# A change to a kernel

A Trainium2 kernel in Tile for eight cores. Each change is traced through the code before it is run; then its result is given, and at the end why.

## The inputs

From the reference program:

~~~python
kernel_name = 'mk_perceiver_d1_seqx_r8_4dff60'
~~~

The reference program's inputs, by name, type and shape, before any split over the cores:

~~~text
x: bfloat16 [64, 64, 128]
ctx_1024: bfloat16 [64, 128, 128]
L0_xattn_Wq: bfloat16 [128, 128]
L0_xattn_bq: bfloat16 [128]
L0_xattn_Wk: bfloat16 [128, 128]
L0_xattn_bk: bfloat16 [128]
L0_xattn_Wv: bfloat16 [128, 128]
L0_xattn_bv: bfloat16 [128]
L0_xattn_Wo: bfloat16 [128, 128]
L0_xattn_bo: bfloat16 [128]
L0_xattn_gamma: bfloat16 [128]
L0_xattn_beta: bfloat16 [128]
L0_attn_Wq: bfloat16 [128, 128]
L0_attn_bq: bfloat16 [128]
L0_attn_Wk: bfloat16 [128, 128]
L0_attn_bk: bfloat16 [128]
L0_attn_Wv: bfloat16 [128, 128]
L0_attn_bv: bfloat16 [128]
L0_attn_Wo: bfloat16 [128, 128]
L0_attn_bo: bfloat16 [128]
L0_ffn_shared_w1: bfloat16 [512, 128]
L0_ffn_shared_w2: bfloat16 [128, 512]
L0_ffn_experts_w1: bfloat16 [8, 512, 128]
L0_ffn_experts_w2: bfloat16 [8, 128, 512]
L0_ffn_gate_w: bfloat16 [8, 128]
~~~

## The kernel

This version passes the check below. Parts that the changes do not touch are left out, as marked.

~~~python
import numpy as np
import ml_dtypes
from contextlib import ExitStack
import concourse.bass as bass
from concourse import mybir
BF = mybir.dt.bfloat16
F32 = mybir.dt.float32
ACT = mybir.ActivationFunctionType
OP = mybir.AluOpType
AX = mybir.AxisListType
def input_shard_spec():
    return {
        "x": (("core_a", "core_b", "hbm"), None, None),
        "ctx_1024": (("core_a", "core_b", "hbm"), None, None),
    }
LAT = {
    ("P", "D"): 190, ("P", "A"): 90, ("P", "P"): 0,
    ("D", "P"): 120, ("D", "A"): 130, ("D", "D"): 60, ("D", "G"): 150,
    ("A", "P"): 90, ("A", "D"): 110, ("A", "A"): 60, ("A", "G"): 150,
    ("G", "A"): 150, ("G", "D"): 150, ("G", "P"): 150, ("G", "G"): 60,
    ("X", "P"): 50, ("X", "A"): 50, ("X", "D"): 50, ("X", "G"): 50,
}
SOFT = 9000
FILL = 0.9
WARM = 5000
class Sched:
    def __init__(self, banks):
        self.ops = []
        self.writer = {}
        self.readers = {}
        self.banks = banks
    def op(self, eng, cost, fn, r="", w="", alloc=None, kind=None, bonus=0, mode=None, tab=None, at=None, alt=None, fix=0):
        r = r.split()
        w = w.split()
        i = len(self.ops)
        o = dict(i=i, eng=eng, cost=cost, fn=fn, r=r, w=w, alloc=alloc, kind=kind, bonus=bonus, mode=mode, tab=tab, at=at, alt=[(eng, cost, fn)] + (alt or []), fix=fix)
        deps = set()
        for n in r:
            if n not in self.writer:
                raise KeyError(n)
            deps |= set(self.writer[n])
        for n in w:
            self.writer.setdefault(n, [])
            if eng != "X" and n in r:
                deps |= set(self.readers.get(n, []))
                self.writer[n] = [i]
            else:
                self.writer[n] = self.writer[n] + [i]
        for n in r:
            if n not in w:
                self.readers.setdefault(n, []).append(i)
        deps.discard(i)
        o["deps"] = deps
        self.ops.append(o)
        return i
    def prepare(self):
# ... lines 57 to 63 left out
        for o in reversed(ops):
            best = 0
            for s in succ[o["i"]]:
                soft = "lastexp" in o["w"] and "lastexp" in ops[s]["r"]
                o["bonus"] = max(o["bonus"], ops[s]["bonus"] - (SOFT if soft else 0))
                best = max(best, prio[s] + LAT.get((o["eng"], ops[s]["eng"]), 0))
            prio[o["i"]] = best + o["cost"]
        self.users = users = {}
        for o in ops:
            for m in set(o["r"] + o["w"]):
                users.setdefault(m, []).append(o["i"])
        self.alloc_names = {o["alloc"] for o in ops if o["alloc"]}
    def run(self, noise, beta, f=1.0):
# ... lines 77 to 92 left out
        while rdy:
            cands = []
            for i, dep in rdy.items():
# ... lines 96 to 98 left out
                if o["alloc"]:
# ... lines 100 to 102 left out
                    bank = min(opts, key=lambda b: (bfree[b], b))
                    tb = max(tb, bfree[bank])
                pick = None
                for k, (e, c, _) in enumerate(o["alt"]):
                    t = tb
                    for pe, pend in dep:
                        t = max(t, pend + LAT.get((pe, e), 0))
                    for m in o["r"]:
                        if m in lastread and lastread[m][0] != e:
                            t = max(t, lastread[m][1] + 60)
                    if e != "X":
                        t = max(t, free[e])
                        if e == "P" and o["mode"] != pmode:
                            t += 100
# ... lines 117 to 122 left out
            lim = t0 + ops[i0]["alt"][k0][1]
            t, i, bank, eng, k = max((c for c in cands if c[3] == eng and c[0] <= lim), key=lambda c: (prio[c[1]] - beta * (c[0] - t0), -c[1]))
            o = ops[i]
            del rdy[i]
# ... lines 127 to 134 left out
            if o["alloc"]:
                owner[bank] = o["alloc"]
                bankof[o["alloc"]] = bank
            for m in set(o["r"] + o["w"]):
                if m in left:
                    if m in o["r"]:
                        lastread[m] = (eng, end[i])
                    left[m] -= 1
                    if left[m] == 0:
                        b = bankof[m]
                        owner[b] = None
                        bfree[b] = max(end[j] for j in users[m]) + 150
            order.append(i)
            for s in succ[i]:
# ... lines 149 to 154 left out
        for i in range(n):
            ops[i]["start"] = start[i]
            ops[i]["bank"] = bankof.get(ops[i]["alloc"])
            ops[i]["eng"], ops[i]["cost"], ops[i]["fn"] = ops[i]["alt"][chosen[i]]
        return max(end), [dict(ops[i]) for i in order]
    def search(self, iters):
        self.prepare()
# ... lines 162 to 166 left out
        for k in range(iters):
# ... lines 168 to 170 left out
            else:
                mask = rng.random(n) < 0.1
                nz, beta = cur + mask * rng.normal(0, 900, n), bb
                f = bf_
            r = self.run(nz, beta, f)
            if r and (best is None or r[0] <= best[0]):
                best = r
                cur, bb, bf_ = nz, beta, f
        print("SEARCH", bb, bf_)
        return best
def kernel(tc, ins, outs):
    nc = tc.nc
    out = outs[0]
    NP = 4
    SC = 8.0 ** -0.5
    SA = 128.0 ** -0.5
# ... lines 187 to 194 left out
    with ExitStack() as es:
        cp = es.enter_context(tc.tile_pool(name="const", bufs=1))
        pp = es.enter_context(tc.tile_pool(name="psum", bufs=1, space=bass.MemoryType.PSUM))
        tiles = {}
        def T(name, shape=None, dtype=BF):
            if name not in tiles:
                tiles[name] = cp.tile(shape, dtype, name=name)
            return tiles[name]
        P = {}
        banks = {"B0": "big", "B1": "big", "s0": "sm", "s1": "sm", "s2": "sm", "s3": "ep"}
        S = Sched(banks)
        def mm(o, l, r, start=True, stop=True, **k):
            nc.tensor.matmul(o, l, r, start=start, stop=stop, **k)
        V, A, G = nc.vector, nc.scalar, nc.gpsimd
        xs = [T(f"x{h}", [128, 2, 128]) for h in range(2)]
        cst = T("cst", [128, 388])
        ident = cst[:, 0:128]
        cen = cst[:, 128:256]
        cmask = cst[:, 256:384]
# ... lines 214 to 218 left out
        def arrive(t, name):
            S.op("X", 0, None, w=name, at=t)
# ... lines 221 to 224 left out
        sp_loads = [
            ("x0", xs[0][:], xr[:, 0:2], 2600, False),
            ("ctxT", T("ctxTall")[:], ins["ctx_1024"][:, :, :].rearrange("b s d -> (b s) d"), 4000, True),
            ("x1", xs[1][:], xr[:, 2:4], 4650, False),
            ("wvT", wvT[:], ins["L0_xattn_Wv"][:, :], 5000, True),
            ("wo", wo[:], ins["L0_xattn_Wo"][:, :], 5600, False),
            ("awq", awq[:], ins["L0_attn_Wq"][:, :], 6000, False),
            ("awk", awk[:], ins["L0_attn_Wk"][:, :], 6400, False),
            ("awv", awv[:], ins["L0_attn_Wv"][:, :], 6800, False),
            ("awoT", awoT[:], ins["L0_attn_Wo"][:, :], 7200, True),
        ]
        act_loads = [
            ("cst", cst[:], cst_d[:, :], 3000),
            ("wk", wk[:], ins["L0_xattn_Wk"][:, :], 4100),
            ("wq", wq[:], ins["L0_xattn_Wq"][:, :], 4300),
        ]
        w1T = {e: T("w1Tall", [128, 9, 512])[:, e] for e in range(9)}
        w2T = {e: T("w2Tall", [128, 4, 9, 128])[:, :, e] for e in range(9)}
        tl = [
            ("w1s", T("w1Tall")[:, 8], ins["L0_ffn_shared_w1"][:, :], 9500),
        ]
        for c in range(4):
            tl.append((f"w2s{c}", T("w2Tall")[:, c, 8], ins["L0_ffn_shared_w2"][:, c * 128 : (c + 1) * 128], 10000 + 500 * c))
        for g in range(2):
            tl.append((f"w1e{g}", T("w1Tall")[:, 4 * g : 4 * g + 4].rearrange("p e h -> p (e h)"), ins["L0_ffn_experts_w1"][4 * g : 4 * g + 4, :, :].rearrange("e h d -> (e h) d"), 14000 + 4000 * g))
            for c in range(4):
                tl.append((f"w2e{g}{c}", T("w2Tall")[:, c, 4 * g : 4 * g + 4].rearrange("p e d -> p (e d)"), ins["L0_ffn_experts_w2"][4 * g : 4 * g + 4, :, c * 128 : (c + 1) * 128].rearrange("e d f -> (e d) f"), 15000 + 4000 * g + 500 * c))
        def row(n):
            return ins[n][:].rearrange("(o d) -> o d", o=1)
        pool_loads = [(browA[0:1, :], row("L0_xattn_bq")), (browA[1:2, :], row("L0_xattn_bk"))]
        for i, n in enumerate(["L0_xattn_bv", "L0_xattn_bo", "L0_attn_bq", "L0_attn_bv", "L0_attn_bo", "L0_xattn_gamma", "L0_xattn_beta"]):
            pool_loads.append((browB[i : i + 1, :], row(n)))
        pool_loads.append((browB[7:15, :], ins["L0_ffn_gate_w"][:, :]))
        for n, t in [(l[0], l[3]) for l in sp_loads + act_loads + tl]:
            arrive(t, n)
        arrive(4000, "browA")
        arrive(7200, "browB")
        eps = T("eps", [128, 1], F32)
        mhalf = T("mhalf", [128, 2], F32)
        m4f = T("m4f", [128, 4], F32)
        colA = T("colA", [128, 2], F32)
        vx = [T(f"vx{h}", [128, 4, 16, 9]) for h in range(2)]
        zero = T("zero", [128, 512])
        S.op("D", 200, lambda: V.memset(zero[:], 0.0), w="zero", bonus=20000)
        warm = pp.tile([128, 512], F32, name="warm", tag="s3")
        def filler(n):
            while n > 0:
                k = min(n, 4)
                mm(warm[:, 0 : 128 * k], zero[:, 0:128], zero[:, 0 : 128 * k])
                n -= k
        S.op("P", 3400, lambda: filler(32), r="zero", w="warm", mode="f", bonus=20000)
        onec = T("onec", [128, 1])
        def f_memsets():
            V.memset(onec[:], 1.0)
            V.memset(eps[:], 1e-5)
            V.memset(mhalf[:], -0.5)
            for h in range(2):
                V.memset(vx[h][:, :, :, 8:9], 1.0)
        S.op("D", 300, f_memsets, w="eps vxo0 vxo1")
        S.op("D", 65, lambda: V.tensor_copy(m4f[:], cst[:, 384:388]), r="cst", w="m4f")
        def ps_name(n, dtype=F32):
            if "keep" in P:
                P[n] = P["keep"]
                return P[n]
            b = P["@" + n]
            shape = [128, 1024] if (banks[b] == "big" or dtype == BF) else [128, 512]
            P[n] = pp.tile(shape, dtype, name=n, tag=b)
            return P[n]
        def alloc(n, dtype=F32):
            return ps_name(n, dtype)
        HB = 8000
        def bonus(h):
            return HB if h == 0 else 0
        def stats(p, src, mv, key_in, key_out, b):
            st = T(f"st_{key_out}", [128, 6], F32)
            S.op("D", 202, lambda: V.bn_stats(st[:], src), r=key_in, w=f"st_{key_out}", bonus=b)
            S.op("D", 75, lambda: V.bn_aggr(mv, st[:]), r=f"st_{key_out}", w=key_out, bonus=b)
        xwT = {}
        def wtrans(n, src, b):
            def f():
                t = alloc(f"p_{n}T", BF)
                nc.tensor.transpose(t[:, 0:128], src[:], ident)
            S.op("P", 107, f, r=f"{n} cst", w=f"p_{n}T", alloc=f"p_{n}T", kind="sm", mode="f", bonus=b)
            dst = T(f"{n}T", [128, 128])
            S.op("A", 240, lambda: A.copy(dst[:], P[f"p_{n}T"][:, 0:128]), r=f"p_{n}T", w=f"{n}T", bonus=b)
            xwT[n] = dst
        wtrans("wk", wk, HB)
        wtrans("wq", wq, HB)
        def fA():
            t = alloc("p_colA", BF)
            nc.tensor.transpose(t[:, 0:2], browA[:], ident[0:2, 0:2])
        S.op("P", 60, fA, r="browA cst", w="p_colA", alloc="p_colA", kind="sm", mode="k", bonus=HB)
        S.op("D", 65, lambda: V.tensor_copy(colA[:], P["p_colA"][:, 0:2]), r="p_colA", w="colA", bonus=HB)
        kT, xhT, q4 = {}, {}, {}
        for h in range(2):
            b = bonus(h)
            mv = T(f"mv{h}", [128, 2, 2], F32)
            for i in range(2):
                stats(None, xs[h][:, i, :], mv[:, i, :], f"x{h}", f"mv{h}{i}", b)
            ln = T(f"ln{h}", [128, 2], F32)
            r1 = T(f"rstd{h}", [128, 2], F32)
            S.op("A", 190, lambda h=h, ln=ln, mv=mv: A.activation(ln[:], mv[:, :, 1], ACT.Ln, bias=eps[:, 0:1]), r=f"mv{h}0 mv{h}1 eps", w=f"ln{h}", bonus=b, tab="e")
            S.op("A", 110, lambda h=h, ln=ln, r1=r1: A.activation(r1[:], ln[:], ACT.Exp, scale=-0.5), r=f"ln{h}", w=f"rstd{h}", bonus=b, tab="e")
            xh = T(f"xh{h}", [128, 2, 128])
            for i in range(2):
                S.op("D", 230, lambda i=i, h=h, xh=xh, mv=mv, r1=r1: V.tensor_scalar(xh[:, i, :], xs[h][:, i, :], mv[:, i, 0:1], r1[:, i : i + 1], op0=OP.subtract, op1=OP.mult), r=f"x{h} rstd{h}", w=f"xh{h}{i}", bonus=b,
                     alt=[("G", 763, lambda i=i, h=h, xh=xh, mv=mv, r1=r1: G.tensor_scalar(xh[:, i, :], xs[h][:, i, :], mv[:, i, 0:1], r1[:, i : i + 1], op0=OP.subtract, op1=OP.mult))])
            def fx(h=h, xh=xh):
                t = alloc(f"p_xhT{h}", BF)
                for i in range(2):
                    nc.tensor.transpose(t[:, i * 128 : (i + 1) * 128], xh[:, i, :], ident)
            S.op("P", 214, fx, r=f"xh{h}0 xh{h}1 cst", w=f"p_xhT{h}", alloc=f"p_xhT{h}", kind="sm", mode="f", bonus=b)
            xhT[h] = T(f"xhT{h}", [128, 256])
            S.op("D", 200, lambda h=h: V.tensor_copy(xhT[h][:], P[f"p_xhT{h}"][:, 0:256]), r=f"p_xhT{h}", w=f"xhT{h}", bonus=b,
                 alt=[("A", 265, lambda h=h: A.copy(xhT[h][:], P[f"p_xhT{h}"][:, 0:256]))])
            def fk(h=h):
                t = alloc(f"p_k{h}")
                mm(t[:], xwT["wk"][:], ctxT[h])
            S.op("P", 330, fk, r="wkT ctxT", w=f"p_k{h}", alloc=f"p_k{h}", kind="sm", mode="f", bonus=b)
            kT[h] = T(f"kT{h}", [128, 512])
            S.op("A", 571, lambda h=h: A.activation(kT[h][:], P[f"p_k{h}"][:], ACT.Identity, bias=colA[:, 1:2]), r=f"p_k{h} colA", w=f"kT{h}", bonus=b,
                 alt=[("D", 658, lambda h=h: V.tensor_scalar(kT[h][:], P[f"p_k{h}"][:], colA[:, 1:2], None, op0=OP.add))])
            def fq(h=h):
                t = alloc(f"p_q{h}")
                mm(t[:, 0:256], xwT["wq"][:], xhT[h][:])
            S.op("P", 215, fq, r=f"wqT xhT{h}", w=f"p_q{h}", alloc=f"p_q{h}", kind="sm", mode="f", bonus=b)
            q4[h] = T(f"q4{h}", [128, 4, 256])
            qT = T(f"qT{h}", [128, 256])
            S.op("D", 392, lambda h=h, qT=qT: V.tensor_scalar(qT[:], P[f"p_q{h}"][:, 0:256], colA[:, 0:1], None, op0=OP.add), r=f"p_q{h} colA", w=f"qT{h}", bonus=b)
            for j in range(4):
                S.op("D", 196, lambda h=h, j=j, qT=qT: V.tensor_scalar(q4[h][:, j, :], qT[:], m4f[:, j : j + 1], None, op0=OP.mult), r=f"qT{h} m4f", w=f"q4{h}{j}", bonus=b,
                     alt=[("A", 350, lambda h=h, j=j, qT=qT: A.mul(q4[h][:, j, :], qT[:], m4f[:, j : j + 1]))])
            def fv(h=h):
                t = alloc(f"p_v{h}")
                for i in range(4):
                    mm(t[:, i * 128 : (i + 1) * 128], ctxT[h][:, i * 128 : (i + 1) * 128], wvT[:])
            S.op("P", 428, fv, r="wvT ctxT", w=f"p_v{h}", alloc=f"p_v{h}", kind="sm", mode="f", bonus=b)
            S.op("D", 600, lambda h=h: V.tensor_copy(vx[h][:, :, :, 0:8], P[f"p_v{h}"][:].rearrange("p (b h d) -> p b h d", b=4, h=16)), r=f"p_v{h} vxo{h}", w=f"vx{h}", bonus=b,
                 alt=[("A", 560, lambda h=h: A.copy(vx[h][:, :, :, 0:8], P[f"p_v{h}"][:].rearrange("p (b h d) -> p b h d", b=4, h=16)))])
        colb = T("colb", [128, 15])
        bv = T("bv", [128, 1], F32)
        def fB():
            t = alloc("p_colB", BF)
            nc.tensor.transpose(t[:, 0:15], browB[:], ident[0:15, 0:15])
        S.op("P", 60, fB, r="browB cst", w="p_colB", alloc="p_colB", kind="sm", mode="k")
        S.op("D", 70, lambda: V.tensor_copy(colb[:], P["p_colB"][:, 0:15]), r="p_colB", w="colb")
        S.op("D", 70, lambda: V.tensor_copy(bv[:], P["p_colB"][:, 0:1]), r="p_colB", w="bv")
        def sel(i):
            return ident[0:15, i : i + 1].to_broadcast([15, 128])
        def fgb():
            t = alloc("p_gb")
            mm(t[:, 0:128], sel(5), browB[:])
            mm(t[:, 128:256], sel(6), browB[:])
            mm(t[:, 256:384], sel(4), browB[:])
        S.op("P", 330, fgb, r="browB cst", w="p_gb", alloc="p_gb", kind="sm", mode="k")
        gb = T("gb", [128, 384], F32)
        S.op("A", 430, lambda: A.copy(gb[:], P["p_gb"][:, 0:384]), r="p_gb", w="gb", alt=[("D", 465, lambda: V.tensor_copy(gb[:], P["p_gb"][:, 0:384]))])
        def fwo():
            t = alloc("p_wo")
            mm(t[:, 0:128], wo[:], cen)
            mm(t[:, 128:256], colb[:, 1:2].to_broadcast([128, 128]), cen)
        S.op("P", 214, fwo, r="wo cst colb", w="p_wo", alloc="p_wo", kind="sm", mode="f")
        wob = T("wob", [128, 2, 256])
        S.op("A", 300, lambda: A.copy(wob[:, 0, :], P["p_wo"][:, 0:256]), r="p_wo", w="wobA", alt=[("D", 330, lambda: V.tensor_copy(wob[:, 0, :], P["p_wo"][:, 0:256]))])
        S.op("D", 330, lambda: V.tensor_tensor(wob[:, 1, :].rearrange("p (a b) -> p a b", a=2), P["p_wo"][:, 0:256].rearrange("p (a b) -> p a b", a=2), gb[:, 0:128].unsqueeze(1).to_broadcast([128, 2, 128]), op=OP.mult), r="p_wo gb", w="wobB")
        xb = {}
        for h in range(2):
            xb[h] = T(f"xb{h}", [128, 2, 128], F32)
            S.op("G", 600, lambda h=h: G.tensor_tensor(xb[h][:], xs[h][:], gb[:, 128:256].unsqueeze(1).to_broadcast([128, 2, 128]), op=OP.add), r=f"x{h} gb", w=f"xb{h}")
        def fm():
            t = alloc("p_m")
            mm(t[:, 0:128], awq[:], awk[:])
            mm(t[:, 128:129], awk[:], colb[:, 2:3])
            mm(t[:, 256:384], awv[:], awoT[:])
            mm(t[:, 384:512], colb[:, 3:4].to_broadcast([128, 128]), awoT[:])
        S.op("P", 350, fm, r="awq awk awv awoT colb", w="p_m", alloc="p_m", kind="sm", mode="f")
        mt = T("mt", [128, 128])
        mvo = T("mvo", [128, 128])
        u = T("u", [128, 1], F32)
        c2 = T("c2", [128, 128], F32)
        S.op("D", 200, lambda: V.tensor_scalar(mt[:], P["p_m"][:, 0:128], SA, None, op0=OP.mult), r="p_m", w="mt", alt=[("A", 240, lambda: A.mul(mt[:], P["p_m"][:, 0:128], SA))])
        S.op("D", 70, lambda: V.tensor_scalar(u[:], P["p_m"][:, 128:129], SA, None, op0=OP.mult), r="p_m", w="u")
        S.op("A", 240, lambda: A.copy(mvo[:], P["p_m"][:, 256:384]), r="p_m", w="mvo", alt=[("D", 200, lambda: V.tensor_copy(mvo[:], P["p_m"][:, 256:384]))])
        S.op("D", 200, lambda: V.tensor_tensor(c2[:], P["p_m"][:, 384:512], gb[:, 256:384], op=OP.add), r="p_m gb", w="c2")
        ex = {}
        x1, x2, x3T, lgs, m8 = {}, {}, {}, {}, {}
        def ln_scale(key, src, dst, n, h, b, scale=1.0):
            l = T(f"l_{key}", [128, 2], F32)
            S.op("A", 190, lambda: A.activation(l[:], src, ACT.Ln, scale=scale, bias=eps[:, 0:1]), r=n, w=f"l_{key}", bonus=b, tab="e")
            S.op("A", 100, lambda: A.activation(dst[:], l[:], ACT.Exp, scale=-0.5), r=f"l_{key}", w=f"r_{key}" + (" lastexp" if key == "30" else ""), bonus=b, tab="e")
        def ln_any(key, src, dst, n, h, b, scale=1.0):
            if key != "31":
                return ln_scale(key, src, dst, n, h, b, scale)
            l = T(f"l_{key}", [128, 2], F32)
            S.op("D", 70, lambda: V.tensor_scalar(l[:], src, scale, 1e-5, op0=OP.mult, op1=OP.add), r=n, w=f"l_{key}", bonus=b)
            S.op("G", 505, lambda: G.tensor_tensor(dst[:], l[:], mhalf[:], op=OP.pow), r=f"l_{key} eps", w=f"r_{key}", bonus=b)
        def silu_table():
            S.op("A", 1400, lambda: A.activation(scr[:], eps[:], ACT.Tanh), r="lastexp eps", w="silutab", bonus=HB + 6000, tab="s")
        scr = T("scr", [128, 1], F32)
        def xattn(h):
            b = bonus(h)
            pair = [2 * h, 2 * h + 1]
            for i, p in enumerate(pair):
                bp = b + (400 if i == 0 else 0)
                ex[p] = T(f"ex{p}", [128, 4, 512])
                for gg in range(2):
                    n = f"p_s{p}{gg}"
                    def fs(gg=gg, n=n, h=h, i=i):
                        s = alloc(n)
                        for bb in range(2):
                            for g in range(2):
                                Gr = gg * 2 + g
                                B = 2 * i + bb
                                mm(s[:, g * 512 + bb * 256 : g * 512 + (bb + 1) * 256],
                                   kT[h][32 * Gr : 32 * Gr + 32, B * 128 : (B + 1) * 128],
                                   q4[h][32 * Gr : 32 * Gr + 32, :, B * 64 : (B + 1) * 64],
                                   tile_position=(32 * Gr, 0))
                    S.op("P", 530, fs, r=f"kT{h} " + " ".join(f"q4{h}{j}" for j in range(4)), w=n, alloc=n, kind="big", mode="r", bonus=bp)
                    S.op("A", 904, lambda p=p, gg=gg, n=n: A.activation(ex[p][:, 2 * gg : 2 * gg + 2, :].rearrange("p a b -> p (a b)"), P[n][:], ACT.Exp, scale=SC), r=n, w=f"ex{p}{gg} lastexp", bonus=bp, tab="e")
                n = f"p_o{p}"
                def fo(p=p, n=n, h=h, i=i):
                    t = alloc(n)
                    o = t[:, 0:144].rearrange("p (h d) -> p h d", h=16)
                    for hd in range(16):
                        for bb in range(2):
                            c0 = bb * 256 + (hd % 4) * 64
                            mm(o[bb * 64 : (bb + 1) * 64, hd, :], ex[p][:, hd // 4, c0 : c0 + 64], vx[h][:, 2 * i + bb, hd, :], tile_position=(0, 64 * bb))
                S.op("P", 910, fo, r=f"ex{p}0 ex{p}1 vx{h}", w=n, alloc=n, kind="sm", mode="c", bonus=bp)
                rc = T("rcall", [128, 64], F32)[:, p * 16 : (p + 1) * 16]
                a = T(f"a{p}", [128, 16, 8])
                def o3(n):
                    return P[n][:, 0:144].rearrange("p (h d) -> p h d", h=16)
                S.op("D", 165, lambda n=n, rc=rc: V.reciprocal(rc, o3(n)[:, :, 8]), r=n, w=f"rc{p}", bonus=bp)
                S.op("D", 202, lambda n=n, rc=rc, a=a: V.tensor_tensor(a[:], o3(n)[:, :, 0:8], rc.unsqueeze(2).to_broadcast([128, 16, 8]), op=OP.mult), r=f"{n} rc{p}", w=f"a{p}", bonus=bp)
        def rest(h):
            b = bonus(h)
            pair = [2 * h, 2 * h + 1]
            def ftr2(name, src):
                def f():
                    t = alloc(name, BF)
                    for i in range(2):
                        nc.tensor.transpose(t[:, i * 128 : (i + 1) * 128], src[i], ident)
                return f
            def evac2(name, dst, key, b):
                S.op("D", 198, lambda: V.tensor_copy(dst[:], P[name][:, 0:256]), r=name, w=key, bonus=b,
                     alt=[("A", 265, lambda: A.copy(dst[:], P[name][:, 0:256]))])
            S.op("P", 215, ftr2(f"p_aT{h}", [T(f"a{p}")[:].rearrange("p h d -> p (h d)") for p in pair]), r=f"a{pair[0]} a{pair[1]}", w=f"p_aT{h}", alloc=f"p_aT{h}", kind="sm", mode="f", bonus=b)
            aT = T(f"aT{h}", [128, 256])
            S.op("D", 265, lambda h=h, aT=aT: V.tensor_scalar(aT[:], P[f"p_aT{h}"][:, 0:256], bv[:, 0:1], None, op0=OP.add), r=f"p_aT{h} bv", w=f"aT{h}", bonus=b,
                 alt=[("A", 358, lambda h=h, aT=aT: A.activation(aT[:], P[f"p_aT{h}"][:, 0:256], ACT.Identity, bias=bv[:, 0:1]))])
            n = f"p_y{h}"
            def fy(n=n, aT=aT):
                t = alloc(n)
                for i in range(2):
                    mm(t[:, i * 256 : (i + 1) * 256], ident, wob[:, :, 128:256], start=True, stop=False)
                    mm(t[:, i * 256 : (i + 1) * 256], aT[:, i * 128 : (i + 1) * 128], wob[:, :, 0:128], start=False, stop=True)
            S.op("P", 850, fy, r=f"aT{h} wobA wobB", w=n, alloc=n, kind="sm", mode="f", bonus=b)
            ss = T(f"ss{h}", [128, 2], F32)
# ... lines 483 to 488 left out
            for i, p in enumerate(pair):
                x1[p] = T(f"x1_{p}", [128, 128], F32)
                S.op("D", 263, lambda n=n, p=p, r1=r1, h=h, i=i: V.scalar_tensor_tensor(x1[p][:], P[n][:, i * 256 + 128 : i * 256 + 256], r1[:, i : i + 1], xb[h][:, i, :], op0=OP.mult, op1=OP.add), r=f"{n} r_1{h} xb{h}", w=f"x1_{p}", bonus=b)
                stats(p, x1[p][:], mv2[:, i, :], f"x1_{p}", f"mv2{p}", b)
            r2 = T(f"r2{h}", [128, 2], F32)
            ln_any(f"2{h}", mv2[:, :, 1], r2, f"mv2{pair[0]} mv2{pair[1]}", h, b)
            def norm(dst, src, mv, rr, i, key, rkeys, b):
                f = lambda e: lambda: e.tensor_scalar(dst[:], src[:], mv[:, i, 0:1], rr[:, i : i + 1], op0=OP.subtract, op1=OP.mult)
                S.op("D", 256, f(V), r=rkeys, w=key, bonus=b)
            xh2 = [T(f"xh2{p}", [128, 128]) for p in pair]
# ... lines 499 to 504 left out
            def fz(n=n, x2T=x2T):
                t = alloc(n)
                mm(t[:, 0:256], mt[:], x2T[:])
            def fvo(n=n, x2T=x2T):
                t = alloc(n.replace("z", "u"))
                for i in range(2):
                    mm(t[:, i * 128 : (i + 1) * 128], x2T[:, i * 128 : (i + 1) * 128], mvo[:])
# ... lines 512 to 516 left out
            S.op("D", 392, lambda n=n, tT=tT: V.tensor_scalar(tT[:], P[n][:, 0:256], u[:, 0:1], None, op0=OP.add), r=f"{n} u", w=f"tT{h}", bonus=b,
                 alt=[("A", 358, lambda n=n, tT=tT: A.activation(tT[:], P[n][:, 0:256], ACT.Identity, bias=u[:, 0:1]))])
            S.op("D", 335, lambda h=h, vo=vo: V.tensor_tensor(vo[:, :, 0:128], P[f"p_u{h}"][:, 0:256].rearrange("p (a b) -> p a b", a=2), c2[:].unsqueeze(1).to_broadcast([128, 2, 128]), op=OP.add), r=f"p_u{h} c2", w=f"vo{h}", bonus=b - 500)
            n = f"p_ss{h}"
            def fss(n=n, tT=tT, x2T=x2T):
                t = alloc(n)
                for i in range(2):
                    c = slice(i * 128, (i + 1) * 128)
                    mm(t[:, c], ident, cmask, start=True, stop=False)
                    mm(t[:, c], tT[:, c], x2T[:, c], start=False, stop=True)
            S.op("P", 430, fss, r=f"tT{h} x2T{h}", w=n, alloc=n, kind="sm", mode="f", bonus=b)
            nmx = T(f"nmx{h}", [128, 2], F32)
            S.op("D", 331, lambda n=n, nmx=nmx, h=h: V.tensor_reduce(nmx[:], P[n][:, 0:256].rearrange("p (a b) -> p a b", a=2), AX.X, OP.max, negate=True), r=n, w=f"nmx{h}", bonus=b)
            pr = [T(f"pr{p}", [128, 128]) for p in pair]
            for i, p in enumerate(pair):
                S.op("A", 251, lambda n=n, nmx=nmx, pr=pr, i=i: A.activation(pr[i][:], P[n][:, i * 128 : (i + 1) * 128], ACT.Exp, bias=nmx[:, i : i + 1]), r=f"{n} nmx{h}", w=f"pr{p} lastexp", bonus=b, tab="e")
            S.op("P", 215, ftr2(f"p_prT{h}", [t[:] for t in pr]), r=f"pr{pair[0]} pr{pair[1]}", w=f"p_prT{h}", alloc=f"p_prT{h}", kind="sm", mode="f", bonus=b)
            prT = T(f"prT{h}", [128, 256])
            evac2(f"p_prT{h}", prT, f"prT{h}", b)
            n = f"p_y2{h}"
            def fy2(n=n, prT=prT, vo=vo):
                t = alloc(n)
                for i in range(2):
                    mm(t[:, i * 129 : (i + 1) * 129], prT[:, i * 128 : (i + 1) * 128], vo[:, i, 0:129])
# ... lines 541 to 544 left out
            for i, p in enumerate(pair):
                x2[p] = T(f"x2_{p}", [128, 128], F32)
                S.op("D", 263, lambda n=n, p=p, rs=rs, i=i: V.scalar_tensor_tensor(x2[p][:], P[n][:, i * 129 : i * 129 + 128], rs[:, i : i + 1], x1[p][:], op0=OP.mult, op1=OP.add), r=f"{n} rs{h} x1_{p}", w=f"x2_{p}", bonus=b)
                stats(p, x2[p][:], mv3[:, i, :], f"x2_{p}", f"mv3{p}", b)
            r3 = T(f"r3{h}", [128, 2], F32)
# ... lines 550 to 558 left out
            lgs[h] = T(f"lgs{h}", [128, 2, 8], F32)
            m8[h] = T(f"m8{h}", [128, 2, 8], F32)
            def flg(n=n, h=h):
                t = alloc(n)
                for i in range(2):
                    mm(t[:, i * 8 : (i + 1) * 8], x3T[h][:, i * 128 : (i + 1) * 128], colb[:, 7:15])
            S.op("P", 60, flg, r=f"x3T{h} colb", w=n, alloc=n, kind="sm", mode="f", bonus=b)
            S.op("D", 70, lambda n=n, h=h: V.tensor_copy(lgs[h][:].rearrange("p a b -> p (a b)"), P[n][:, 0:16]), r=n, w=f"lgs{h}", bonus=b)
            for i in range(2):
                S.op("D", 70, lambda h=h, i=i: V.max(m8[h][:, i, :], lgs[h][:, i, :]), r=f"lgs{h}", w=f"m8{h}", bonus=b)
        xattn(0)
        xattn(1)
        okA = T("okA", [128, 64], F32)
        okB = T("okB", [128, 64], F32)
        ok = T("ok", [128, 64])
        okf = T("okf", [1, 1], F32)
        flag = T("flag", [1, 1], mybir.dt.int32)
        allrc = T("rcall")
        S.op("G", 350, lambda: G.tensor_scalar(okA[:], allrc[:], 1e30, None, op0=OP.is_le), r="rc0 rc1 rc2 rc3", w="okA", bonus=HB)
        S.op("G", 350, lambda: G.tensor_scalar(okB[:], allrc[:], 1e-37, None, op0=OP.is_ge), r="rc0 rc1 rc2 rc3", w="okB", bonus=HB)
        S.op("G", 350, lambda: G.tensor_tensor(ok[:], okA[:], okB[:], op=OP.mult), r="okA okB", w="ok", bonus=HB)
        def fok():
            t = alloc("p_ok")
            mm(t[0:1, 0:64], onec[:], ok[:])
        S.op("P", 110, fok, r="ok eps", w="p_ok", alloc="p_ok", kind="sm", mode="k", bonus=HB)
        S.op("D", 90, lambda: V.tensor_reduce(okf[:], P["p_ok"][0:1, 0:64], AX.X, OP.min), r="p_ok", w="okf", bonus=HB)
        S.op("D", 70, lambda: V.tensor_copy(flag[:], okf[:]), r="okf", w="flag", bonus=HB)
        rest(0)
        rest(1)
        silu_table()
        def fallback(done, todo):
            later = {m for q in todo for m in q["r"] + q["w"]}
            kept = {q["alloc"] for q in done if q["alloc"] and q["alloc"] in later}
            keptP = {n: P[n] for n in kept}
            spare = [k for k in banks if k not in {P["@" + n] for n in kept}]
            assert {"B0", "B1", "s3"} <= set(spare)
            def ps(bank, name, dtype=F32):
                wide = dtype == BF or banks[bank] == "big"
                return pp.tile([128, 2048 if dtype == BF and banks[bank] == "big" else 1024 if wide else 512], dtype, name=name, tag=bank)
            for p in range(NP):
                h, i = p // 2, p % 2
                o_ps = ps("s3", f"so{p}")
                o = o_ps[:, 0:144].rearrange("p (h d) -> p h d", h=16)
                for half in range(2):
                    sc = ps("B0", f"ssc{p}{half}")
                    for q in range(8):
                        hd = half * 8 + q
                        Gr, j = hd // 4, hd % 4
                        for bb in range(2):
                            B = 2 * i + bb
                            mm(sc[64 * bb : 64 * bb + 64, q * 128 : (q + 1) * 128],
                               q4[h][32 * Gr : 32 * Gr + 32, j, B * 64 : (B + 1) * 64],
                               kT[h][32 * Gr : 32 * Gr + 32, B * 128 : (B + 1) * 128],
                               tile_position=(32 * Gr, 64 * bb))
                    mx = T("s_mx", [128, 8], F32)
                    V.tensor_reduce(mx[:], sc[:].rearrange("p (a b) -> p a b", a=8), AX.X, OP.max, negate=True)
                    V.tensor_scalar(mx[:], mx[:], SC, None, op0=OP.mult)
                    e8 = T("s_e8", [128, 8, 128])
                    for q in range(8):
                        A.activation(e8[:, q, :], sc[:, q * 128 : (q + 1) * 128], ACT.Exp, scale=SC, bias=mx[:, q : q + 1])
                    et = ps("B1", f"set{p}{half}", BF)
                    for q in range(8):
                        nc.tensor.transpose(et[:, q * 128 : (q + 1) * 128], e8[:, q, :], ident)
                    e8T = T("s_e8T", [128, 8, 128])
                    V.tensor_copy(e8T[:].rearrange("p a b -> p (a b)"), et[:, 0:1024])
                    for q in range(8):
                        for bb in range(2):
                            mm(o[bb * 64 : (bb + 1) * 64, half * 8 + q, :], e8T[:, q, bb * 64 : (bb + 1) * 64], vx[h][:, 2 * i + bb, half * 8 + q, :], tile_position=(0, 64 * bb))
                rc = T("s_rc", [128, 16], F32)
                V.reciprocal(rc[:], o[:, :, 8])
                V.tensor_tensor(T(f"a{p}")[:], o[:, :, 0:8], rc[:].unsqueeze(2).to_broadcast([128, 16, 8]), op=OP.mult)
            stale = {f"a{p}" for p in range(NP)}
            redo = []
            for q in done:
                if any(m in stale for m in q["r"]) and not any(m in ("a0", "a1", "a2", "a3") for m in q["w"]):
                    redo.append(q)
                    stale |= set(q["w"])
            last = {}
            for k, q in enumerate(redo):
                for m in q["r"] + q["w"]:
                    last[m] = k
            held = {}
            for k, q in enumerate(redo):
                n = q["alloc"]
                if n in kept:
                    P["keep"] = keptP[n]
                elif n:
                    P["@" + n] = bank = [x for x in spare if x not in held.values()][0]
                    held[n] = bank
                q["fn"]()
                P.pop("keep", None)
                for m in q["r"] + q["w"]:
                    if m in held and last[m] == k:
                        held.pop(m)
            P.update(keptP)
        gt = {}
        for h in range(2):
            b = bonus(h) + 8000
            d = T(f"d{h}", [128, 2], F32)
            th = T(f"th{h}", [128, 2], F32)
            g2 = T(f"g2{h}", [128, 2], F32)
            ga = T(f"ga{h}", [128, 2, 8], F32)
            gm = T(f"gm{h}", [128, 2, 8], F32)
            gt[h] = T(f"gt{h}", [128, 2, 8], F32)
            bc = lambda ap: ap.unsqueeze(2).to_broadcast([128, 2, 8])
            rr = f"m8{h} lgs{h}"
            S.op("D", 70, lambda h=h, d=d: V.tensor_tensor(d[:], m8[h][:, :, 0], m8[h][:, :, 1], op=OP.subtract), r=rr, w=f"d{h}", bonus=b)
            S.op("A", 110, lambda th=th, d=d: A.activation(th[:], d[:], ACT.Tanh, scale=0.5), r=f"d{h} silutab", w=f"th{h}", bonus=b, tab="s")
            S.op("D", 70, lambda th=th, g2=g2: V.tensor_scalar(g2[:], th[:], -0.5, 0.5, op0=OP.mult, op1=OP.add), r=f"th{h}", w=f"g2{h}", bonus=b)
            S.op("D", 75, lambda h=h, ga=ga: V.tensor_tensor(ga[:], lgs[h][:], bc(m8[h][:, :, 0]), op=OP.is_ge), r=rr, w=f"ga{h}", bonus=b)
            S.op("D", 75, lambda h=h, gm=gm: V.tensor_tensor(gm[:], lgs[h][:], bc(m8[h][:, :, 1]), op=OP.is_ge), r=rr, w=f"gm{h}", bonus=b)
            S.op("D", 75, lambda ga=ga, th=th: V.tensor_tensor(ga[:], ga[:], bc(th[:]), op=OP.mult), r=f"ga{h} th{h}", w=f"ga{h}", bonus=b)
            S.op("D", 75, lambda ga=ga, g2=g2: V.tensor_tensor(ga[:], ga[:], bc(g2[:]), op=OP.add), r=f"ga{h} g2{h}", w=f"ga{h}", bonus=b)
            S.op("D", 75, lambda h=h, ga=ga, gm=gm: V.tensor_tensor(gt[h][:], ga[:], gm[:], op=OP.mult), r=f"ga{h} gm{h}", w=f"gt{h}", bonus=b)
        order = [8, 0, 1, 2, 3, 4, 5, 6, 7]
        acc = {p: T(f"acc{p}", [128, 128], F32) for p in range(NP)}
        mineA = T("mineA", [128, 2, 128])
        mine = {0: mineA[:, 0, :], 1: mineA[:, 1, :], 2: T("mine2", [128, 128])[:], 3: T("mine3", [128, 128])[:]}
        def accumulate(p, e, n, c0, k, b):
            if k == 0:
                S.op("D", 200, lambda: V.tensor_tensor(acc[p][:], P[n][:, c0 : c0 + 128], x2[p][:], op=OP.add), r=f"{n} x2_{p}", w=f"acc{p}", bonus=b)
            else:
                last = k == 8
                dst = mine[p] if last else acc[p][:]
                h, i = p // 2, p % 2
                S.op("D", 263, lambda: V.scalar_tensor_tensor(dst, P[n][:, c0 : c0 + 128], gt[h][:, i, e : e + 1], acc[p][:], op0=OP.mult, op1=OP.add), r=f"{n} gt{h} acc{p}", w=f"mine{p}" if last else f"acc{p}", bonus=b)
        def wkey(e):
            return "w1s" if e == 8 else f"w1e{e // 4}"
        def w2key(e):
            return " ".join(("w2s%d" % c if e == 8 else "w2e%d%d" % (e // 4, c)) for c in range(4))
# ... lines 689 to 691 left out
            def fh(e=e, n=n):
                t = alloc(n)
                for c in range(4):
                    mm(t[:, c * 256 : (c + 1) * 256], w1T[e][:, c * 128 : (c + 1) * 128], x3T[0][:])
# ... lines 696 to 699 left out
            def fe(e=e, n=n, hs=hs):
                t = alloc(n)
                for i in range(2):
                    for c in range(4):
                        mm(t[:, i * 128 : (i + 1) * 128], hs[:, c, i * 128 : (i + 1) * 128], w2T[e][:, c], start=(c == 0), stop=(c == 3))
# ... lines 705 to 712 left out
                def fh(n=n, es=es, p=p):
                    t = alloc(n)
                    for q, e in enumerate(es):
                        for c in range(4):
                            mm(t[:, q * 512 + c * 128 : q * 512 + (c + 1) * 128], w1T[e][:, c * 128 : (c + 1) * 128], x3T[1][:, (p - 2) * 128 : (p - 1) * 128])
# ... lines 718 to 721 left out
                def fe(es=es, n=n, hs=hs):
                    t = alloc(n)
                    for q, e in enumerate(es):
                        for c in range(4):
                            mm(t[:, q * 128 : (q + 1) * 128], hs[:, q, c, :], w2T[e][:, c], start=(c == 0), stop=(c == 3))
# ... lines 727 to 730 left out
        def fsend(src, every, stores):
            with tc.collective(replica_groups=[list(range(8))], shared_outs=[every[:]], sems=1) as cc:
                (recv,) = cc.sems
                cc.remote_dma_broadcast_einops(every[:], src, remote_sem=recv, repeat="R p f -> S p R f")
                cc.wait_inc(recv, 16, acquire=[every[:]])
            for dst, sl in stores:
                nc.sync.dma_start(out=dst, in_=every[:, :, sl])
# ... lines 738 to 743 left out
        mk, plan = S.search(200)
# ... lines 745 to 748 left out
        print("PLAN", tc_dbg)
        with tc.manual_schedule():
            for _, dst, src, _ in act_loads:
                nc.scalar.dma_start(out=dst, in_=src)
            for _, dst, src, _, tr in sp_loads:
                nc.sync.dma_start(out=dst, in_=src, transpose=tr)
            for _, dst, src, _ in tl:
                nc.sync.dma_start(out=dst, in_=src, transpose=True)
            for dst, src in pool_loads:
                nc.gpsimd.dma_start(out=dst, in_=src)
# ... lines 759 to 761 left out
            for o in plan:
                if not guarded and o["start"] >= moe0 and o["fn"] is not None:
                    guarded = True
                    good = nc.values_load(flag[0:1, 0:1], min_val=0, max_val=128)
                    with tc.If(good >= 0):
                        fallback([q for q in plan if q["fn"] is not None and q["start"] < moe0], [q for q in plan if q["fn"] is not None and q["start"] >= moe0])
                if o["fn"] is None:
# ... lines 769 to 779 left out
~~~

## The check

Each version is built for the chip and then run in the instruction-level simulator with its race detector on. The run must end, and the outputs must be finite and agree with the reference within bounds. A version can fail by a data race, a semaphore race, a deadlock, NaN or inf, wrong values, a read of memory that it has not written, or a refusal by the build. The simulator fills memory that was never written with NaN and refuses most reads of bytes that still belong to an earlier tile. Tile gives a tile its slot at its first write; tiles of one tag take their slots in the order in which the code first writes them, while other ready work may be reordered; a deadlock over slots is found when the kernel is built.

## Change 1, to the kernel above

~~~diff
--- before.py
+++ after.py
@@ -263,7 +263,8 @@
         mhalf = T("mhalf", [128, 2], F32)
         m4f = T("m4f", [128, 4], F32)
         colA = T("colA", [128, 2], F32)
-        vx = [T(f"vx{h}", [128, 4, 16, 9]) for h in range(2)]
+        vxm = T("vxm", [128, 8, 16, 9])
+        vx = [vxm[:, 4 * h : 4 * h + 4] for h in range(2)]
         zero = T("zero", [128, 512])
         S.op("D", 200, lambda: V.memset(zero[:], 0.0), w="zero", bonus=20000)
         warm = pp.tile([128, 512], F32, name="warm", tag="s3")
@@ -316,6 +317,8 @@
         S.op("P", 60, fA, r="browA cst", w="p_colA", alloc="p_colA", kind="sm", mode="k", bonus=HB)
         S.op("D", 65, lambda: V.tensor_copy(colA[:], P["p_colA"][:, 0:2]), r="p_colA", w="colA", bonus=HB)
         kT, xhT, q4 = {}, {}, {}
+        kTm = T("kTm", [128, 1024])
+        q4m = T("q4m", [128, 4, 512])
         for h in range(2):
             b = bonus(h)
             mv = T(f"mv{h}", [128, 2, 2], F32)
@@ -341,14 +344,14 @@
                 t = alloc(f"p_k{h}")
                 mm(t[:], xwT["wk"][:], ctxT[h])
             S.op("P", 330, fk, r="wkT ctxT", w=f"p_k{h}", alloc=f"p_k{h}", kind="sm", mode="f", bonus=b)
-            kT[h] = T(f"kT{h}", [128, 512])
+            kT[h] = kTm[:, 512 * h : 512 * h + 512]
             S.op("A", 571, lambda h=h: A.activation(kT[h][:], P[f"p_k{h}"][:], ACT.Identity, bias=colA[:, 1:2]), r=f"p_k{h} colA", w=f"kT{h}", bonus=b,
                  alt=[("D", 658, lambda h=h: V.tensor_scalar(kT[h][:], P[f"p_k{h}"][:], colA[:, 1:2], None, op0=OP.add))])
             def fq(h=h):
                 t = alloc(f"p_q{h}")
                 mm(t[:, 0:256], xwT["wq"][:], xhT[h][:])
             S.op("P", 215, fq, r=f"wqT xhT{h}", w=f"p_q{h}", alloc=f"p_q{h}", kind="sm", mode="f", bonus=b)
-            q4[h] = T(f"q4{h}", [128, 4, 256])
+            q4[h] = q4m[:, :, 256 * h : 256 * h + 256]
             qT = T(f"qT{h}", [128, 256])
             S.op("D", 392, lambda h=h, qT=qT: V.tensor_scalar(qT[:], P[f"p_q{h}"][:, 0:256], colA[:, 0:1], None, op0=OP.add), r=f"p_q{h} colA", w=f"qT{h}", bonus=b)
             for j in range(4):
@@ -595,38 +598,41 @@
             def ps(bank, name, dtype=F32):
                 wide = dtype == BF or banks[bank] == "big"
                 return pp.tile([128, 2048 if dtype == BF and banks[bank] == "big" else 1024 if wide else 512], dtype, name=name, tag=bank)
-            for p in range(NP):
-                h, i = p // 2, p % 2
-                o_ps = ps("s3", f"so{p}")
-                o = o_ps[:, 0:144].rearrange("p (h d) -> p h d", h=16)
-                for half in range(2):
-                    sc = ps("B0", f"ssc{p}{half}")
-                    for q in range(8):
-                        hd = half * 8 + q
-                        Gr, j = hd // 4, hd % 4
-                        for bb in range(2):
-                            B = 2 * i + bb
-                            mm(sc[64 * bb : 64 * bb + 64, q * 128 : (q + 1) * 128],
-                               q4[h][32 * Gr : 32 * Gr + 32, j, B * 64 : (B + 1) * 64],
-                               kT[h][32 * Gr : 32 * Gr + 32, B * 128 : (B + 1) * 128],
-                               tile_position=(32 * Gr, 64 * bb))
-                    mx = T("s_mx", [128, 8], F32)
-                    V.tensor_reduce(mx[:], sc[:].rearrange("p (a b) -> p a b", a=8), AX.X, OP.max, negate=True)
-                    V.tensor_scalar(mx[:], mx[:], SC, None, op0=OP.mult)
-                    e8 = T("s_e8", [128, 8, 128])
-                    for q in range(8):
-                        A.activation(e8[:, q, :], sc[:, q * 128 : (q + 1) * 128], ACT.Exp, scale=SC, bias=mx[:, q : q + 1])
-                    et = ps("B1", f"set{p}{half}", BF)
-                    for q in range(8):
-                        nc.tensor.transpose(et[:, q * 128 : (q + 1) * 128], e8[:, q, :], ident)
-                    e8T = T("s_e8T", [128, 8, 128])
-                    V.tensor_copy(e8T[:].rearrange("p a b -> p (a b)"), et[:, 0:1024])
-                    for q in range(8):
-                        for bb in range(2):
-                            mm(o[bb * 64 : (bb + 1) * 64, half * 8 + q, :], e8T[:, q, bb * 64 : (bb + 1) * 64], vx[h][:, 2 * i + bb, half * 8 + q, :], tile_position=(0, 64 * bb))
-                rc = T("s_rc", [128, 16], F32)
+            aB = T("s_aB", [64, 8, 128])
+            mx = T("s_mx", [128, 8], F32)
+            e8 = T("s_e8", [128, 8, 128])
+            e8T = T("s_e8T", [128, 8, 128])
+            rc = T("s_rc", [64, 16], F32)
+            qB = T("s_qB", [128, 4, 64])
+            kB = T("s_kB", [128, 128])
+            vB = T("s_vB", [128, 16, 9])
+            with tc.For_i(0, 8) as B:
+                V.tensor_copy(qB[:], q4m[:, :, bass.ds(B * 64, 64)])
+                V.tensor_copy(kB[:], kTm[:, bass.ds(B * 128, 128)])
+                V.tensor_copy(vB[:], vxm[:, bass.ds(B, 1), :, :].rearrange("p a h d -> p (a h) d"))
+                sc = ps("B0", "ssc")
+                for hd in range(16):
+                    Gr, j = hd // 4, hd % 4
+                    mm(sc[64 * (hd % 2) : 64 * (hd % 2) + 64, (hd // 2) * 128 : (hd // 2 + 1) * 128],
+                       qB[32 * Gr : 32 * Gr + 32, j, :],
+                       kB[32 * Gr : 32 * Gr + 32, :],
+                       tile_position=(32 * Gr, 64 * (hd % 2)))
+                V.tensor_reduce(mx[:], sc[:].rearrange("p (a b) -> p a b", a=8), AX.X, OP.max, negate=True)
+                V.tensor_scalar(mx[:], mx[:], SC, None, op0=OP.mult)
+                for q in range(8):
+                    A.activation(e8[:, q, :], sc[:, q * 128 : (q + 1) * 128], ACT.Exp, scale=SC, bias=mx[:, q : q + 1])
+                et = ps("B1", "set", BF)
+                for q in range(8):
+                    nc.tensor.transpose(et[:, q * 128 : (q + 1) * 128], e8[:, q, :], ident)
+                V.tensor_copy(e8T[:].rearrange("p a b -> p (a b)"), et[:, 0:1024])
+                o_ps = ps("s3", "so")
+                o = o_ps[0:64, 0:144].rearrange("p (h d) -> p h d", h=16)
+                for hd in range(16):
+                    mm(o[:, hd, :], e8T[:, hd // 2, 64 * (hd % 2) : 64 * (hd % 2) + 64], vB[:, hd, :])
                 V.reciprocal(rc[:], o[:, :, 8])
-                V.tensor_tensor(T(f"a{p}")[:], o[:, :, 0:8], rc[:].unsqueeze(2).to_broadcast([128, 16, 8]), op=OP.mult)
+                V.tensor_tensor(aB[:, bass.ds(B, 1), :].rearrange("p a (h d) -> p (a h) d", h=16), o[:, :, 0:8], rc[:].unsqueeze(2).to_broadcast([64, 16, 8]), op=OP.mult)
+            for B in range(8):
+                V.tensor_copy(T(f"a{B // 2}")[64 * (B % 2) : 64 * (B % 2) + 64], aB[:, B, :].rearrange("p (h d) -> p h d", h=16))
             stale = {f"a{p}" for p in range(NP)}
             redo = []
             for q in done:
~~~

### Trace

1. Hunks in order.
 - `vx`: two tiles become halves of `vxm` [128, 8, 16, 9].
 - `kTm` [128, 1024] and `q4m` [128, 4, 512] are added before the h loop.
 - `kT[h]` becomes columns 512h to 512h+511 of `kTm`; `q4[h]` becomes columns 256h to 256h+255 of each plane of `q4m`.
 - `fallback`: the unrolled p/half loops become `tc.For_i(0, 8)` over B. New SBUF tiles are `aB`, `qB`, `kB` and `vB`; `rc` shrinks to 64 partitions. PSUM tags B0, B1 and s3 stay in use. After the loop, eight copies fill `a0`..`a3`.

2. Is the new branch executed? `good = nc.values_load(flag[0:1, 0:1], min_val=0, max_val=128)` and `tc.If(good >= 0)`: `flag` is the minimum of column counts, each 0 to 128, so the condition always holds. The new body runs in the check.

3. Do the merged tiles keep all bytes written under the right index?
 - `vxm[:, 4*h : 4*h+4]`: h=0 gives blocks 0..3 and h=1 gives 4..7. `f_memsets` writes column 8 of each, and the vx ops write columns 0..7. Block B sits at index B.
 - `kT[1]` is columns 512..1023. Old block B of half h was at B*128 within it, so global block B is at B*128: B=0 gives 0, B=5 gives 640 = 512 + 128, B=7 gives 896.
 - `q4m` uses B*64: B=5 gives 320 = 256 + 64, B=7 gives 448..511, inside 512.
 - `kT[h][:]`, `q4[h][:, j, :]` and `vx[h][:, 2*i+bb, hd, :]` are slices of a slice and keep their shapes.
 All bytes are written by plan ops that the redo and fallback reads depend on. No gap.

4. Are the loop's copies legal? `V.tensor_copy(qB[:], q4m[:, :, bass.ds(B*64, 64)])` is [128, 4, 64] on both sides. `kB` is [128, 128]. `vB` receives [128, 1, 16, 9] regrouped to [128, 16, 9]. All are VectorE reads of SBUF with a runtime free offset in bf16, so element alignment holds. The matmuls then read only fixed addresses. One `qB` across trips is rewritten at trip B+1 after the matmuls of trip B; the default back edge is a full barrier.

5. Does the score layout carry through?
 - hd=0: partitions 0..63, columns 0..127. hd=1: partitions 64..127, the same columns. hd=7: partitions 64..127, columns 384..511. hd=15: partitions 64..127, columns 896..1023.
 - All 128 x 1024 fp32 are written, so the `tensor_reduce` reads no unwritten bytes.
 - `mx` [128, 8] holds the negated maximum per (row, q); `e8` is normalised by it, and transposing slice q puts head 2q in columns 0..63 and head 2q+1 in 64..127.
 - `e8T[:, hd // 2, 64 * (hd % 2) : ...]` therefore selects head hd. Output is 64 query rows by 9. The numbers are right if the writes land.

6. Does the score write respect PSUM banks? `sc` is [128, 1024] fp32, 4 KiB per partition, two banks: columns 0..511 and 512..1023.
 - `Gr, j = hd // 4, hd % 4` with `tile_position=(32 * Gr, 64 * (hd % 2))`, column block hd // 2.
 - hd 0, 1, 2, 3: Gr 0, column blocks 0, 0, 1, 1, first bank.
 - hd 4, 5, 6, 7: Gr 1, column blocks 2, 2, 3, 3, still the first bank.
 - hd 8..11: Gr 2, blocks 4, 4, 5, 5, second bank. hd 12..15: Gr 3, blocks 6, 6, 7, 7, second bank.
 So each bank receives two row tiles, at rows 0 and 32 or at rows 64 and 96.

7. What did the old loop do? With half=0, q=0..3 had Gr 0 in columns 0..511 and q=4..7 had Gr 1 in columns 512..1023. With half=1 it was Gr 2 and Gr 3, in a fresh `ssc{p}{half}` tile after the previous one was read. One bank met one row tile per tile. `fs` likewise writes `s[:, g * 512 + ...]` with `Gr = gg * 2 + g`, one row tile per bank. The change removes that separation.

8. Does anything order hd=2 against hd=4? Both have column tile 0 and write partitions 0..63, quadrants 0 and 1, in the first bank: columns 128..255 from row tile 0 and 256..383 from row tile 32. hd=3 lies between, on column tile 64. hd=3 against hd=5 collides likewise in quadrants 2 and 3.
 - Their column ranges are disjoint, so there is no data dependence, and both are on TensorE, where Tile leaves queue order only and excepts different row tiles from its bank safety.
 - The Trainium skill's PSUM page says different row tiles cannot access the same bank at the same time, that software must synchronise them, and that such writes into one bank x quadrant raise the collision error or give wrong sums.
 - Could program order suffice? The TensorE page says matmuls complete in order but that packed row tiles start about 4 ns apart and run concurrently. A 128-column matmul lasts much longer, so the two streams overlap. Nothing closes this suspicion.

9. Remaining places, briefly.
 - `et` uses 1024 bf16 columns of a B1 tile, 2 KiB, one bank; transposes use the full array.
 - `o_ps[0:64, 0:144]`: 16 matmuls with K=128, one row placement, columns 9hd..9hd+8, each a single start/stop group, so clearing bits loses nothing.
 - The `tensor_tensor` has one PSUM input and `rc` on 64 partitions; the broadcast is [64, 16, 8].
 - `aB[:, bass.ds(B, 1), :]` writes rows B=0..7, all read after the loop. The copy to `a{B // 2}` at partition 64*(B % 2) has one SBUF input, so the two-input quadrant hazard does not arise.
 - tags: `so` follows `warm` in s3, and the redo takes spare banks after the loop's tiles; each loop tile has its reader before the next use.
 - SBUF growth is a few KiB at most (`aB` 2 KiB, `qB` 512 B, `kB` 256 B, `vB` 288 B); the total cannot be formed.
 - Whether the builder objects to `For_i` inside `If` under `manual_schedule` rests on unseen behaviour.

10. Weighing. Layout, indices, loop copies and PSUM reuse hold. The fault is step 8: on the first trip, B=0, two row tiles write one bank x quadrant with no ordering, on every schedule since the heads are issued consecutively. This is forecast as a PSUM bank conflict, met before any wrong value is compared. The main doubt is whether the checker models row-tile concurrency, with some doubt on the dynamic loop's build.

Verdict before the run: it fails with a data race (chance of passing: 25 in 100).

### Result

The version failed with a data race.

~~~text
concourse.bass_interp.WorkerRaceCondition: Worker process crashed during simulation: 1 (exit code 1), 2 (exit code 1), 3 (exit code 1), 4 (exit code 1), 5 (exit code 1), 6 (exit code 1), 7 (exit code 1), 8 (exit code 1)
Worker 1 raised bass_rust.PsumBankConflict: PSUM bank conflict (core 0): PE WRITE(ssc_782) and the earlier PE WRITE(ssc_782) both use PSUM bank 4, partitions 0-31, and nothing orders them: the earlier instruction is PE instruction #502 and engine PE is only synchronized with PE instructions through #486. PSUM collision: two Tensor Engine matmuls from different row tiles (stationary operands at SBUF partitions 0 and 32, tiling mode 32x64) write the same PSUM bank quadrant (partitions 0-63 and 0-63) without ordering. The PE array runs different row tiles of one tiling mode concurrently; on trn2  [cut]
Prior Instruction I-785 :  PE Matmult out=[dt.float32@ssc_782_set+128:[[1024, 64], [1, 128]]] in=[dt.bfloat16@s_kB_765_set:[[128, 32], [1, 128]], dt.bfloat16@s_qB_764_set+128:[[256, 32], [1, 64]]] start_tensor_calc=True stop_tensor_calc=True tile_size=(32, 64) tile_position=(0, 0) ldweights=False  layer=timed_kernel
Current Instruction I-787 :  PE Matmult out=[dt.float32@ssc_782_set+256:[[1024, 64], [1, 128]]] in=[dt.bfloat16@s_kB_765_set+4096:[[128, 32], [1, 128]], dt.bfloat16@s_qB_764_set+8192:[[256, 32], [1, 64]]] start_tensor_calc=True stop_tensor_calc=True tile_size=(32, 64) tile_position=(32, 0) ldweights=False  layer=timed_kernel
Prior Instruction Traceback:
File "kernel.py", line 773, in kernel
fallback([q for q in plan if q["fn"] is not None and q["start"] < moe0], [q for q in plan if q["fn"] is not None and q["start"] >= moe0])
File "kernel.py", line 616, in fallback
mm(sc[64 * (hd % 2) : 64 * (hd % 2) + 64, (hd // 2) * 128 : (hd // 2 + 1) * 128],
~~~

## Trying a fix

Step 8 found this fault: I-785 and I-787 are heads 2 and 4, from row tiles 0 and 32, unordered in bank 4, partitions 0-63. Each row tile needs its own bank. B1 is free until `et`, so B0 and B1 supply four. The message is cut.

~~~diff
--- before.py
+++ after.py
@@ -611,15 +611,19 @@
                 V.tensor_copy(kB[:], kTm[:, bass.ds(B * 128, 128)])
                 V.tensor_copy(vB[:], vxm[:, bass.ds(B, 1), :, :].rearrange("p a h d -> p (a h) d"))
-                sc = ps("B0", "ssc")
+                sc = [ps(f"B{k}", f"ssc{k}") for k in range(2)]
                 for hd in range(16):
                     Gr, j = hd // 4, hd % 4
-                    mm(sc[64 * (hd % 2) : 64 * (hd % 2) + 64, (hd // 2) * 128 : (hd // 2 + 1) * 128],
+                    c0 = 512 * (Gr % 2) + 128 * (j // 2)
+                    mm(sc[Gr // 2][64 * (hd % 2) : 64 * (hd % 2) + 64, c0 : c0 + 128],
                        qB[32 * Gr : 32 * Gr + 32, j, :],
                        kB[32 * Gr : 32 * Gr + 32, :],
                        tile_position=(32 * Gr, 64 * (hd % 2)))
-                V.tensor_reduce(mx[:], sc[:].rearrange("p (a b) -> p a b", a=8), AX.X, OP.max, negate=True)
+                for g in range(4):
+                    c0 = 512 * (g % 2)
+                    V.tensor_reduce(mx[:, 2 * g : 2 * g + 2], sc[g // 2][:, c0 : c0 + 256].rearrange("p (a b) -> p a b", a=2), AX.X, OP.max, negate=True)
                 V.tensor_scalar(mx[:], mx[:], SC, None, op0=OP.mult)
                 for q in range(8):
-                    A.activation(e8[:, q, :], sc[:, q * 128 : (q + 1) * 128], ACT.Exp, scale=SC, bias=mx[:, q : q + 1])
+                    c0 = 512 * ((q // 2) % 2) + 128 * (q % 2)
+                    A.activation(e8[:, q, :], sc[q // 4][:, c0 : c0 + 128], ACT.Exp, scale=SC, bias=mx[:, q : q + 1])
                 et = ps("B1", "set", BF)
                 for q in range(8):
~~~

Four heads of one `Gr` now fill 256 columns of one bank, and no other row tile writes there in the loop. Block q still holds heads 2q and 2q+1, so everything from `e8` on keeps its indices, and the reads cover written columns only. B1 now serves scores and then `et`, whose transposes depend on `e8` and thus on all score reads. No PSUM tag is added. The remaining risk is a fault later in the loop or the redo that the crash hid. Chance of passing: 80 in 100.

The patched version passed the check.

The run confirms the patched version passes; it was not run on a chip. The patch cures the fault and keeps the `For_i` loop. "whose transposes depend on `e8` and thus on all score reads" is false for the first: it reads only slice 0, and the B1 slot makes `et` wait for `ssc1`'s readers. So every transpose now waits for the last exponential, which the failed version did not require. "no other row tile writes there in the loop" holds for the score matmuls only: the full-array transposes of `et` write the first bank of B1, which held `Gr` 2, after those reads. "needs its own bank" is stricter than the message, which names one bank quadrant.

## Why change 1 failed

The deciding rule, in the message and the Trainium skill's PSUM page, is that matmuls from different row tiles of one tiling mode may not write one bank and quadrant at once, and that software must order them. Before the change the old loop protected these lines by its layout: each bank of a score tile held one `Gr`, and the other two came in a fresh tile after the first had been read. A chip would be harmed: the same page measured error 1004 at four or more fp32 columns.

The trace in hindsight. The forecast was right, by the right cause. Steps 6 to 8 decided it, and they hold. The result settles the doubt in step 10 whether the checker models row-tile concurrency. The patched version keeps the `For_i` inside `If` and passes, so the doubt about its build closes as well. Step 9 left the SBUF total unformed, and the build reached simulation.

To carry over. When matmuls with different `tile_position` rows are repacked into one PSUM tile, tabulate row tile, bank and partition quadrant for every matmul, and check that no bank quadrant receives two row tiles with nothing ordering them.
